# A change to a kernel

A Trainium2 kernel in Tile. Each change is traced through the code before it is run; then its result is given, and at the end why.

## The inputs

From the reference program:

~~~python
kernel_name = 'mk_seq_postln_d1_jaxref_r4_426656'
_drawn_inputs = setup_inputs
def setup_inputs(seed: int=0):
    np.random.seed(seed)
    _w = jnp.asarray
    def _L0_attn_setup():
        import jax, jax.numpy as jnp
        import numpy as np
        from jax import lax
        H = 16
        MB = 16
        LR = 1.0
        ROPE_BASE = 10000.0
        LN_EPS = 1e-05
        def _rotate_half(u):
            u1, u2 = jnp.split(u, 2, axis=-1)
            return jnp.concatenate([-u2, u1], axis=-1)
        key = jax.random.key(seed)
        ks = jax.random.split(key, 4)
        B, S, D = (4, 1024, 512)
        x = jax.random.normal(ks[0], (B, S, D), dtype=jnp.float32)
        scale = 1.0 / np.sqrt(D)
        Wk = jax.random.normal(ks[1], (D, D), dtype=jnp.float32) * scale
        Wv = jax.random.normal(ks[2], (D, D), dtype=jnp.float32) * scale
        Wo = jax.random.normal(ks[3], (D, D), dtype=jnp.float32) * scale
        ln_gamma = jnp.ones((D,), dtype=jnp.float32)
        ln_beta = jnp.zeros((D,), dtype=jnp.float32)
        return {'x': x, 'Wk': Wk, 'Wv': Wv, 'Wo': Wo, 'ln_gamma': ln_gamma, 'ln_beta': ln_beta}
    _L0_attn_in = _L0_attn_setup()
    def _L0_ffn_setup():
        import jax, jax.numpy as jnp
        import numpy as np
        H = 512
        E = 8
        TOPK = 2
        I_MOE = 256
        I_SH = 1024
        def _silu_and_mul(gu):
            g, u = jnp.split(gu, 2, axis=-1)
            return jax.nn.silu(g) * u
        key = jax.random.key(seed)
        ks = jax.random.split(key, 6)
        s = lambda *sh: 1.0 / np.sqrt(sh[-2])
        hidden_states = jax.random.normal(ks[0], (2, 256, H), dtype=jnp.float32)
        w_gate = jax.random.normal(ks[1], (H, E), dtype=jnp.float32) * (1.0 / np.sqrt(H))
        w_gate_up = jax.random.normal(ks[2], (E, H, 2 * I_MOE), dtype=jnp.float32) * (1.0 / np.sqrt(H))
        w_down = jax.random.normal(ks[3], (E, I_MOE, H), dtype=jnp.float32) * (1.0 / np.sqrt(I_MOE))
        w_sh_gate_up = jax.random.normal(ks[4], (H, 2 * I_SH), dtype=jnp.float32) * (1.0 / np.sqrt(H))
        w_sh_down = jax.random.normal(ks[5], (I_SH, H), dtype=jnp.float32) * (1.0 / np.sqrt(I_SH))
        return {'hidden_states': hidden_states, 'w_gate': w_gate, 'w_gate_up': w_gate_up, 'w_down': w_down, 'w_sh_gate_up': w_sh_gate_up, 'w_sh_down': w_sh_down}
    _L0_ffn_in = _L0_ffn_setup()
    _d = {'L0_attn_x': _L0_attn_in['x'], 'L0_attn_Wk': _L0_attn_in['Wk'], 'L0_attn_Wv': _L0_attn_in['Wv'], 'L0_attn_Wo': _L0_attn_in['Wo'], 'L0_attn_ln_gamma': _L0_attn_in['ln_gamma'], 'L0_attn_ln_beta': _L0_attn_in['ln_beta'], 'L0_ffn_w_gate': _L0_ffn_in['w_gate'], 'L0_ffn_w_gate_up': _L0_ffn_in['w_gate_up'], 'L0_ffn_w_down': _L0_ffn_in['w_down'], 'L0_ffn_w_sh_gate_up': _L0_ffn_in['w_sh_gate_up'], 'L0_ffn_w_sh_down': _L0_ffn_in['w_sh_down']}
    _x0 = _d['L0_attn_x']
    _d['L0_attn_x'] = jax.random.normal(jax.random.fold_in(jax.random.key(seed), 1), (4, 512, 512), dtype=_x0.dtype)
    del _x0
    return _d
def setup_inputs(seed=0):
    import zlib
    import numpy as np
    out = dict(_drawn_inputs(seed))
    spreads = {'L0_attn_ln_gamma': (1.0, 0.2), 'L0_attn_ln_beta': (0.0, 0.1)}
    factors = {}
    for name, (base, spread) in spreads.items():
        noise = np.random.default_rng([zlib.crc32(name.encode()), seed]).standard_normal(out[name].shape)
        drawn = base * np.exp(spread * noise) if base else spread * noise
        out[name] = jnp.asarray(drawn.astype(out[name].dtype))
    for name, factor in factors.items():
        out[name] = (out[name] * factor).astype(out[name].dtype)
    return out
~~~

## The kernel

This version passes the check below. Parts that the changes do not touch are left out, as marked.

~~~python
from contextlib import ExitStack
import numpy as np
import concourse.bass as bass
import concourse.tile as tile
from concourse import mybir
from concourse._compat import with_exitstack
from concourse.masks import make_identity
F32 = mybir.dt.float32
F16 = mybir.dt.float16
I32 = mybir.dt.int32
AF = mybir.ActivationFunctionType
ALU = mybir.AluOpType
AX = mybir.AxisListType
PSUM = bass.MemoryType.PSUM
DRAM = bass.MemoryType.DRAM
B, S, D, H, DH, MB = 4, 512, 512, 16, 32, 16
P = 128
NTOK = B * S
NT = NTOK // P
NK = D // P
NE = 8
NI = 256
NSH = 1024
WS = 64.0
LN_EPS = 1e-5
MAGIC = float(0x5F3759DF - (1 << 22))
NS = (2 * NTOK + NE * (P - 1)) // P
@with_exitstack
# ... lines 29 to 35 stand in the diff
    x1d = dram.tile([NTOK, D], F32, name="x1d")
    yd = dram.tile([NTOK, D], F32, name="yd")
    eod = dram.tile([NS * P, D], F32, name="eod")
    sm = ctx.enter_context(tc.tile_pool(name="sm", bufs=4))
    def pool(stack, name, bufs, **kw):
        return stack.enter_context(tc.tile_pool(name=name, bufs=bufs, **kw))
    pg = pool(ctx, "pg", 3, space=PSUM)
    rt = pool(ctx, "rt", 1)
    xr_ = pool(ctx, "xr", 2)
    shw = pool(ctx, "shw", 1)
    xtq = [None] * 4
    xtq[3] = pool(ctx, "xt3", 1)
    low = pool(ctx, "low", 1, side="right")
    xstk = [ExitStack() for _ in range(3)]
    for q in (2, 1, 0):
        xtq[q] = pool(xstk[q], f"xt{q}", 1, side="right")
    ident = const.tile([P, P], F32, name="ident")
    make_identity(nc, ident)
    att = ctx.enter_context(ExitStack())
    ac = pool(att, "ac", 1)
    wk = low.tile([P, NK, 2, D], F16, name="wk", tag="wa")
    wv = low.tile([P, NK, 2, D], F16, name="wv", tag="wb")
    wo = ac.tile([P, NK, 2, D], F16, name="wo")
    wld = att.enter_context(tc.tile_pool(name="wld", bufs=3))
    pw = att.enter_context(tc.tile_pool(name="pw", bufs=1, space=PSUM))
    pu = att.enter_context(tc.tile_pool(name="pu", bufs=1, space=PSUM))
    ld = att.enter_context(tc.tile_pool(name="ld", bufs=2))
    wrk = att.enter_context(tc.tile_pool(name="wrk", bufs=2))
    kv = att.enter_context(tc.tile_pool(name="kv", bufs=2))
    def split_w(pl, hi, lo, src, s=WS, t=None):
        if t is None:
            t = pl.tile([P, D], F32, name="wraw")
        SY.dma_start(t, src)
        A.activation(hi, t, AF.Copy, scale=s)
        V.scalar_tensor_tensor(lo, t, s, hi, ALU.mult, ALU.subtract)
        return t
    def prep_w(dst, src, k, scale, fold=None):
        return split_w(wld, dst[:, k, 0], dst[:, k, 1], src[:, k],
                       scale if fold is None else fold)
    def prod3(ps, lh, ll, w, k, first, last):
# ... lines 76 to 193 stand in the diff
        y = sm.tile([P, 1], F32, name="y")
        V.tensor_scalar(y.bitcast(I32), h.bitcast(I32), -0.5, MAGIC, ALU.mult, ALU.add)
        t = sm.tile([P, 1], F32, name="t")
        for i in range(3):
            V.tensor_tensor(t, y, y, ALU.mult)
            V.tensor_tensor(t, t, h, ALU.mult)
            if i < 2:
                V.scalar_tensor_tensor(y, t, 1.5, y, ALU.subtract, ALU.mult)
            else:
# ... lines 203 to 279 stand in the diff
    NF = NSH // P
    NH = NF // 2
    nsl = [0]
    sps = [pg, pg]
    acc = {}
    def gate_up(q, f, ahl):
        xt = XT[q]
        ps = []
        for half in range(2):
            p_ = sps[0].tile([P, 4 * P], F32, name="g")
            fs = slice(half * NSH + f * P, half * NSH + (f + 1) * P)
            for k in range(NK):
                for i, (a, b) in enumerate(((0, 0), (0, 1), (1, 0))):
                    PE.matmul(p_, wsg[:, k, a, fs], xt[:, k, b],
                              start=(k == 0 and i == 0), stop=(k == NK - 1 and i == 2))
# ... lines 295 to 301 stand in the diff
            A.activation(sg, ps[0], AF.Silu, scale=1.0 / WS)
            V.scalar_tensor_tensor(sg, ps[1], 1.0 / WS, sg, ALU.mult, ALU.mult)
            A.copy(a[:, 0], sg)
            (V if q >= 2 else G).tensor_tensor(a[:, 1], sg, a[:, 0], ALU.subtract)
        ahl[f] = a
    def down(q, hf, ahl):
        last = q == 3 and hf == 1
        p_ = {}
        def part(j, fs):
            cs = slice(j * P, (j + 1) * P)
            if j not in p_:
                p_[j] = sps[1].tile([P, D], F32, name="g")
            for f in fs:
                a = ahl[hf * NH + f]
                prod3(p_[j], a[:, 0, cs], a[:, 1, cs], wsd, hf * NH + f, f == 0, f == NH - 1)
        def finish(j):
            m = 4 * q + j
            if q >= 2:
                x1 = acc[m]
            else:
                x1 = xr_.tile([P, D], F32, name="x1r")
                SY.dma_start(x1, (yd if hf else x1d)[m * P:(m + 1) * P])
            with tc.high_priority():
                V.scalar_tensor_tensor(x1, p_[j], 1.0 / WS, x1, ALU.mult, ALU.add)
            if q >= 2 and hf:
                final_norm(m, x1)
            elif q < 2:
                SY.dma_start(yd[m * P:(m + 1) * P], x1)
        for j in range(4):
            if last and j < 2:
                part(j, range(NH - 1))
                if j == 0:
                    continue
                for jj in range(2):
                    part(jj, [NH - 1])
                    finish(jj)
                continue
            part(j, range(NH // 2))
            yield q, -1
            part(j, range(NH // 2, NH))
            finish(j)
            yield q, -1
    def shared(qs):
        pend = None
        for q in qs:
            ahl = {}
            for f in range(NF):
                yield from gate_up(q, f, ahl)
                if pend is not None:
                    yield from pend
                    pend = None
                if f % NH == NH - 1:
                    pend = down(q, f // NH, ahl)
        yield from pend
# ... lines 356 to 475 stand in the diff
    G.iota(iota_p, pattern=[[P, NT]], base=0, channel_multiplier=1,
           allow_small_or_imprecise_dtypes=True)
    iota_l = rt.tile([P, P], F32, name="iota_l")
    G.iota(iota_l, pattern=[[1, P]], base=0, channel_multiplier=0,
           allow_small_or_imprecise_dtypes=True)
    ones = rt.tile([P, P], F16, name="ones")
    G.memset(ones, 1.0)
    pidx = rt.tile([P, 1], F32, name="pidx")
    G.tensor_copy(pidx, iota_p[:, 0:1])
    tri = rt.tile([P, P], F16, name="tri")
    V.tensor_scalar(tri, iota_l, pidx, None, ALU.is_gt)
    NSP = 40
    TN = NT * NE
    w1 = rt.tile([P, NT], F32, name="w1")
    w2 = rt.tile([P, NT], F32, name="w2")
    s1 = rt.tile([P, NT], I32, name="s1")
    s2 = rt.tile([P, NT], I32, name="s2")
    inv = rt.tile([P, NSP], I32, name="inv")
    etile = rt.tile([P, NSP], I32, name="etile")
    def routing(fill):
        tmp_ = [0]
        def tmp(shape, dt=F32):
            tmp_[0] += 1
            return rtmp.tile(shape, dt, name=f"r{tmp_[0]}")
        def be(t):
            return t.rearrange("p (t o) -> p t o", o=1).to_broadcast([P, NT, NE])
        def bt(t, n=NT):
            return t.rearrange("p (o e) -> p o e", o=1).to_broadcast([P, n, t.shape[-1]])
        ie = iota_l[:, :NE]
        def onehot(l):
            mx = tmp([P, NT])
            V.tensor_reduce(mx, l, AX.X, ALU.max)
            eq = tmp([P, NT, NE])
            V.tensor_tensor(eq, l, be(mx), ALU.is_equal)
            V.scalar_tensor_tensor(eq, eq, -float(NE), bt(ie), ALU.mult, ALU.add)
            mn = tmp([P, NT])
            V.tensor_reduce(mn, eq, AX.X, ALU.min)
            V.tensor_tensor(eq, eq, be(mn), ALU.is_equal)
            return mx, eq
        m1, o1 = onehot(lg)
        l2 = tmp([P, NT, NE])
        V.scalar_tensor_tensor(l2, o1, -1e30, lg, ALU.mult, ALU.add)
        m2, o2 = onehot(l2)
        d = tmp([P, NT])
        V.tensor_tensor(d, m1, m2, ALU.subtract)
        A.activation(d, d, AF.Tanh, scale=0.5)
        V.tensor_scalar(w1, d, 0.5, 0.5, ALU.mult, ALU.add)
        V.tensor_scalar(w2, d, -0.5, 0.5, ALU.mult, ALU.add)
        mm = tmp([P, NT, NE], F16)
        V.tensor_tensor(mm, o1, o2, ALU.add)
        pump(fill, 5)
        rk = pr.tile([P, NT, NE], F32, name="g")
        PE.matmul(rk, tri, mm, start=True, stop=False, skip_group_check=True)
        for j in range(1, NT):
            PE.matmul(rk[:, j:], ones, mm[:, :NT - j], start=False, stop=(j == NT - 1),
                      skip_group_check=True)
        ct = pr.tile([P, NE], F32, name="g")
        for j in range(NT):
            PE.matmul(ct, ones, mm[:, j], start=(j == 0), stop=(j == NT - 1))
        ci = tmp([P, NE], I32)
        V.tensor_copy(ci, ct)
        V.tensor_scalar(ci, ci, P - 1, None, ALU.add)
        V.tensor_scalar(ci, ci, 7, None, ALU.arith_shift_right)
        cum = tmp([P, NE])
        V.tensor_copy(cum, ci)
        t8 = cum
        for sft in (1, 2, 4):
            n8 = tmp([P, NE])
            V.tensor_copy(n8[:, :sft], t8[:, :sft])
            V.tensor_tensor(n8[:, sft:], t8[:, sft:], t8[:, :NE - sft], ALU.add)
            t8 = n8
        base = tmp([P, NE])
        V.tensor_tensor(base, t8, cum, ALU.subtract)
        V.tensor_scalar(base, base, float(P), None, ALU.mult)
        le = tmp([P, NSP, NE])
        V.tensor_tensor(le, bt(t8, NSP),
                        iota_l[:, :NSP].rearrange("p (s o) -> p s o", o=1).to_broadcast([P, NSP, NE]),
                        ALU.is_le)
        ef = tmp([P, NSP])
        V.tensor_reduce(ef, le, AX.X, ALU.add)
        V.tensor_scalar(etile, ef, float(NE - 1), None, ALU.min)
        slot = tmp([P, NT, NE])
        V.tensor_tensor(slot, rk, bt(base), ALU.add)
        pi = pr.tile([P, NSP], F32, name="g")
        prod = tmp([P, NT, NE])
        pump(fill, 2)
        for ch, (o, si) in enumerate(((o1, s1), (o2, s2))):
            V.tensor_tensor(prod, o, slot, ALU.mult)
            sf = tmp([P, NT])
            V.tensor_reduce(sf, prod, AX.X, ALU.add)
            V.tensor_copy(si, sf)
            hi = tmp([P, NT], I32)
            V.tensor_scalar(hi, si, 7, None, ALU.arith_shift_right)
            hf = tmp([P, NT])
            V.tensor_copy(hf, hi)
            lf = tmp([P, NT])
            V.scalar_tensor_tensor(lf, hf, -float(P), sf, ALU.mult, ALU.add)
            for m in range(NT):
                if m % 4 == 0:
                    pump(fill, 2)
                ol = rtmp.tile([P, P], F16, name="ol", bufs=4)
                V.tensor_scalar(ol, iota_l, lf[:, m:m + 1], None, ALU.is_equal)
                oh = rtmp.tile([P, NSP], F16, name="oh", bufs=4)
                V.tensor_scalar(oh, iota_l[:, :NSP], hf[:, m:m + 1], iota_p[:, m:m + 1],
                                ALU.is_equal, ALU.mult)
                PE.matmul(pi, ol, oh, start=(ch == 0 and m == 0), stop=(ch == 1 and m == NT - 1))
        after.clear()
        after["V"] = V.tensor_copy(inv, pi)
    with tc.tile_pool(name="rtmp", bufs=1, side="right") as rtmp:
        routing(gsh)
    wstk = ExitStack()
    wex = pool(wstk, "wex", 1)
    NCH = NK + NI // P
    wea = wex.tile([P, NE, NCH, 2, D], F16, name="wea")
    slots = wea.rearrange("p e k h d -> p (e k) (h d)")
    AHEAD = 8
    with tc.tile_pool(name="wl2", bufs=2) as wl2, behind():
        for i in range(NE * NCH):
            e, k = divmod(i, NCH)
            t = None
            if i < NE * NCH - AHEAD:
                t = slots[:, NE * NCH - AHEAD + i % AHEAD].bitcast(F32)
            split_w(wl2, wea[:, e, k, 0], wea[:, e, k, 1],
                    wgu[e, :, k] if k < NK else wdn[e, :, k - NK], t=t)
    run_to(gsh, 1, 0)
    xstk[0].close()
    for _ in range(4):
        run_to(gsh, 1, NF - 1)
    xstk[1].close()
    regs = []
    rp_stk = ExitStack()
    rp = pool(rp_stk, "rp", 2, side="right")
    ex = {}
    def ex_load(s):
        if s % 8 == 0:
            _, r = nc.values_load_multi_w_load_instructions(
                etile[0:1, s:s + 8], engines=[mybir.EngineType.PE], min_val=0, max_val=NE - 1,
                skip_runtime_bounds_check_because="the minimum with NE - 1 bounds it")
            regs.extend(r)
        xg = rp.tile([P, D], F32, name="xg", bufs=4)
        G.indirect_dma_start(out=xg, out_offset=None, in_=x1d[:, :],
                             in_offset=bass.IndirectOffsetOnAxis(ap=inv[:, s:s + 1], axis=0))
        ex[s] = xg
    def ex_t(s):
        xg = ex[s]
        tp = pr.tile([P, NK, P], F32, name="g")
        for k in range(NK):
            PE.transpose(tp[:, k], xg[:, k * P:(k + 1) * P], ident)
        xh = rp.tile([P, 2, NK, P], F16, name="xgh")
        A.copy(xh[:, 0], tp)
        V.tensor_tensor(xh[:, 1], tp, xh[:, 0], ALU.subtract)
        ex[s] = xh
    def ex_up(s, part):
        e = bass.ds(regs[s], 1)
        if part == 0:
            ex[s] = (ex[s], pr.tile([P, 2 * NI], F32, name="g"))
        xh, gu = ex[s]
        for k in range(2 * part, 2 * part + 2):
            for i, (a, b) in enumerate(((0, 0), (0, 1), (1, 0))):
                PE.matmul(gu, xh[:, a, k], wea[:, e, k, b, :], start=(k == 0 and i == 0),
                          stop=(k == NK - 1 and i == 2))
        if part == 0:
            return
        sg = rp.tile([P, NI], F32, name="sge")
        A.activation(sg, gu[:, :NI], AF.Silu, scale=1.0 / WS)
        V.scalar_tensor_tensor(sg, gu[:, NI:], 1.0 / WS, sg, ALU.mult, ALU.mult)
        ex[s] = sg
    def ex_at(s):
        sg = ex[s]
        ta = pg.tile([P, 2, P], F32, name="g")
        for k in range(2):
            PE.transpose(ta[:, k], sg[:, k * P:(k + 1) * P], ident)
        ah = rp.tile([P, 2, 2, P], F16, name="ah")
        A.copy(ah[:, 0], ta)
        V.tensor_tensor(ah[:, 1], ta, ah[:, 0], ALU.subtract)
        ex[s] = ah
    def ex_dn(s):
        e = bass.ds(regs[s], 1)
        ah = ex.pop(s)
        eo = pg.tile([P, D], F32, name="g")
        for k in range(2):
            for i, (a, b) in enumerate(((0, 0), (0, 1), (1, 0))):
                PE.matmul(eo, ah[:, a, k], wea[:, e, NK + k, b, :], start=(k == 0 and i == 0),
                          stop=(k == 1 and i == 2))
        es = rp.tile([P, D], F32, name="es")
        A.activation(es, eo, AF.Copy, scale=1.0 / WS)
        SY.dma_start(eod[s * P:(s + 1) * P], es)
    def ok(s):
        return 0 <= s < NS
    g3 = shared([2, 3])
    for s in range(-4, NS + 1):
# ... lines 667 to 670 left out
        elif s == NS:
            pump(g3, 2)
# ... lines 673 to 676 left out
        elif s == NS:
            pump(g3, 2)
        if ok(s + 1):
            ex_t(s + 1)
        if s == 0:
            pump(gsh, 99)
        if ok(s - 1):
            ex_dn(s - 1)
    rp_stk.close()
    wstk.close()
    fin = pool(ctx, "fin", 4)
    def combine(m, y, src):
        e1 = fin.tile([P, D], F32, name="e1")
        G.indirect_dma_start(out=e1, out_offset=None, in_=eod[:, :],
                             in_offset=bass.IndirectOffsetOnAxis(ap=s1[:, m:m + 1], axis=0))
        e2 = fin.tile([P, D], F32, name="e2")
        G.indirect_dma_start(out=e2, out_offset=None, in_=eod[:, :],
                             in_offset=bass.IndirectOffsetOnAxis(ap=s2[:, m:m + 1], axis=0))
        SY.dma_start(y, src[m * P:(m + 1) * P])
        A.activation(e1, e1, AF.Copy, scale=w1[:, m:m + 1])
        V.scalar_tensor_tensor(e1, e2, w2[:, m:m + 1], e1, ALU.mult, ALU.add)
        G.tensor_tensor(y, e1, y, ALU.add)
    def final_norm(m, y):
        st = sm.tile([P, 6], F32, name="st")
        V.bn_stats(st, y)
        mv = sm.tile([P, 2], F32, name="mv")
        V.bn_aggr(mv, st)
        r = rstd(mv)
        nb = sm.tile([P, 1], F32, name="nb")
        V.tensor_scalar(nb, mv[:, 0:1], r, -1.0, ALU.mult, ALU.mult)
        A.activation(y, y, AF.Identity, scale=r, bias=nb)
        SY.dma_start(out[m * P:(m + 1) * P], y)
    for m in range(8, NT):
        acc[m] = fin.tile([P, D], F32, name=f"acc{m}", bufs=1)
        combine(m, acc[m], x1d)
# ... lines 712 to 731 left out
def layout(i):
    x = np.asarray(i["L0_attn_x"]).reshape(B, NT, 2, MB, D)
    xr = np.ascontiguousarray(x.transpose(1, 0, 3, 2, 4).reshape(NTOK, D))
    xT = np.ascontiguousarray(xr.reshape(NT, P, NK, P).transpose(0, 3, 2, 1))
# ... lines 736 to 766 left out
~~~

## The check

Each version is built for the chip and then run in the instruction-level simulator with its race detector on. The run must end, and the outputs must be finite and agree with the reference within bounds. A version can fail by a data race, a semaphore race, a deadlock, NaN or inf, wrong values, a read of memory that it has not written, or a refusal by the build. The simulator fills memory that was never written with NaN and refuses most reads of bytes that still belong to an earlier tile. Tile gives a tile its slot at its first write; tiles of one tag take their slots in the order in which the code first writes them, while other ready work may be reordered; a deadlock over slots is found when the kernel is built.

## Change 1, to the kernel above

~~~diff
--- before.py
+++ after.py
@@ -29,7 +29,10 @@
 def fused(ctx, tc, x, xT, wkT, wvT, woT, gamma, beta, cosT, sinT, wg, wgu, wdn,
           shg, shd, out, dbg=None):
     nc = tc.nc
-    ctx.enter_context(tc.manual_schedule(engines={mybir.EngineType.PE}))
+    ET = mybir.EngineType
+    pinned = ctx.enter_context(ExitStack())
+    pinned.enter_context(tc.manual_schedule(
+        engines={ET.PE, ET.DVE, ET.Activation, ET.Pool, ET.SP}))
     V, A, G, PE, SY = nc.vector, nc.scalar, nc.gpsimd, nc.tensor, nc.sync
     const = ctx.enter_context(tc.tile_pool(name="const", bufs=1))
     dram = ctx.enter_context(tc.tile_pool(name="dram", bufs=1, space=DRAM))
@@ -76,118 +79,254 @@
         PE.matmul(ps, lh, w[:, k, 0], start=first, stop=False)
         PE.matmul(ps, lh, w[:, k, 1], start=False, stop=False)
         PE.matmul(ps, ll, w[:, k, 0], start=False, stop=last)
-    kT, kn, vs, vfs = {}, {}, {}, {}
-    pj = {}
-    def load_x(m, eng=G):
-        xt = ld.tile([P, NK, P], F32, name="xt")
-        SY.dma_start(xt, xT[m])
-        xh = wrk.tile([P, NK, P], F16, name="xh")
-        A.copy(xh, xt)
-        xl = wrk.tile([P, NK, P], F16, name="xl")
-        eng.tensor_tensor(xl, xt, xh, ALU.subtract)
-        pj[m] = [xh, xl, None, None]
-    def proj_k(m, part):
-        st = pj[m]
-        if part == 0:
-            st[2] = pg.tile([P, D], F32, name="g")
-        kp = st[2]
-        for k in range(2 * part, 2 * part + 2):
-            prod3(kp, st[0][:, k], st[1][:, k], wk, k, k == 0, k == NK - 1)
-        if part == 0:
-            return
-        kp3 = kp.rearrange("p (h d) -> p h d", d=DH)
-        t1 = wrk.tile([P, H, DH], F32, name="t1")
-        t2 = wrk.tile([P, H, DH], F32, name="t2", bufs=1)
+    ev = []
+    def at(t, fn, *a):
+        ev.append((t, len(ev), fn, a))
+    def run_events():
+        for _, _, fn, a in sorted(ev, key=lambda e: e[:2]):
+            fn(*a)
+        ev.clear()
+    S = [dict() for _ in range(NT)]
+    PER = 16.15
+    C1 = 1.0 / WS
+    def tile_events(m, o):
+        d = S[m]
+        def load():
+            d["xt"] = ld.tile([P, NK, P], F32, name="xt")
+            SY.dma_start(d["xt"], xT[m])
+        def xh():
+            d["xh"] = wrk.tile([P, NK, P], F16, name="xh")
+            A.copy(d["xh"], d["xt"])
+        def xl():
+            d["xl"] = wrk.tile([P, NK, P], F16, name="xl")
+            (V if m == 0 else G).tensor_tensor(d["xl"], d["xt"], d["xh"], ALU.subtract)
+        def k_mm(part):
+            if part == 0:
+                d["kp"] = pg.tile([P, D], F32, name="g")
+            for k in range(2 * part, 2 * part + 2):
+                prod3(d["kp"], d["xh"][:, k], d["xl"][:, k], wk, k, k == 0, k == NK - 1)
+        def v_mm(part):
+            if part == 0:
+                d["vp"] = pg.tile([P, D], F32, name="g")
+            for k in range(2 * part, 2 * part + 2):
+                prod3(d["vp"], d["xh"][:, k], d["xl"][:, k], wv, k, k == 0, k == NK - 1)
         hf = DH // 2
-        V.tensor_tensor(t1, kp3, cosb[:, m:m + 1].to_broadcast([P, H, DH]), ALU.mult)
-        V.tensor_tensor(t2[:, :, :hf], kp3[:, :, hf:],
-                        sinb[:, m:m + 1, :hf].to_broadcast([P, H, hf]), ALU.mult)
-        V.tensor_tensor(t2[:, :, hf:], kp3[:, :, :hf],
-                        sinb[:, m:m + 1, hf:].to_broadcast([P, H, hf]), ALU.mult)
-        kf = t1.rearrange("p h d -> p (h d)")
-        G.tensor_tensor(kf, kf, t2.rearrange("p h d -> p (h d)"), ALU.add)
-        khl = wrk.tile([P, 2, D], F16, name="khl")
-        A.copy(khl[:, 0], kf)
-        G.tensor_tensor(khl[:, 1], kf, khl[:, 0], ALU.subtract)
-        st[3] = (kf, khl)
-    def proj_v(m):
-        st = pj[m]
-        vp = pg.tile([P, D], F32, name="g")
-        for k in range(NK):
-            prod3(vp, st[0][:, k], st[1][:, k], wv, k, k == 0, k == NK - 1)
-        vf = kv.tile([P, D], F32, name="vf", bufs=3)
-        A.activation(vf, vp, AF.Copy, scale=1.0 / WS)
-        vh = kv.tile([P, 2, D], F16, name="vh")
-        A.copy(vh[:, 0], vf)
-        G.tensor_tensor(vh[:, 1], vf, vh[:, 0], ALU.subtract)
-        vs[m], vfs[m] = vh, vf
-    def k_t(m):
-        kf, khl = pj[m][3]
-        k2 = kv.tile([P, 2, 2, D], F16, name="k2")
-        for c in range(2):
-            for u in range(2):
-                SY.dma_start(k2[u:P:2, c], khl[c:P:2])
-        tp = pg.tile([P, NK, P], F32, name="g")
-        for k in range(NK):
-            PE.transpose(tp[:, k], kf[:, k * P:(k + 1) * P], ident)
-        kt2 = kv.tile([P, 2, NK, P], F32, name="kt2")
-        tpv = tp.rearrange("p k (j c) -> p k j c", c=2)
-        for c in range(2):
-            A.activation(kt2[:, c].rearrange("p k (j u) -> p k j u", u=2),
+        def rope1():
+            d["t1"] = wrk.tile([P, H, DH], F32, name="t1")
+            kp3 = d["kp"].rearrange("p (h d) -> p h d", d=DH)
+            V.tensor_tensor(d["t1"], kp3, cosb[:, m:m + 1].to_broadcast([P, H, DH]), ALU.mult)
+        def rope2(i):
+            if i == 0:
+                d["t2"] = wrk.tile([P, H, DH], F32, name="t2", bufs=1)
+            kp3 = d["kp"].rearrange("p (h d) -> p h d", d=DH)
+            a, b = slice(i * hf, (i + 1) * hf), slice((1 - i) * hf, (2 - i) * hf)
+            V.tensor_tensor(d["t2"][:, :, a], kp3[:, :, b],
+                            sinb[:, m:m + 1, a].to_broadcast([P, H, hf]), ALU.mult)
+        def kadd():
+            d["kf"] = d["t1"].rearrange("p h d -> p (h d)")
+            G.tensor_tensor(d["kf"], d["kf"], d["t2"].rearrange("p h d -> p (h d)"), ALU.add)
+        def khi():
+            d["khl"] = wrk.tile([P, 2, D], F16, name="khl")
+            A.copy(d["khl"][:, 0], d["kf"])
+        def klo():
+            G.tensor_tensor(d["khl"][:, 1], d["kf"], d["khl"][:, 0], ALU.subtract)
+        def kdup():
+            d["k2"] = kv.tile([P, 2, 2, D], F16, name="k2")
+            for c in range(2):
+                for u in range(2):
+                    SY.dma_start(d["k2"][u:P:2, c], d["khl"][c:P:2])
+        def ktr():
+            d["tp"] = pg.tile([P, NK, P], F32, name="g")
+            for k in range(NK):
+                PE.transpose(d["tp"][:, k], d["kf"][:, k * P:(k + 1) * P], ident)
+        def kt2(c):
+            if c == 0:
+                d["kt2"] = kv.tile([P, 2, NK, P], F32, name="kt2")
+            tpv = d["tp"].rearrange("p k (j c) -> p k j c", c=2)
+            A.activation(d["kt2"][:, c].rearrange("p k (j u) -> p k j u", u=2),
                          tpv[:, :, :, c:c + 1].to_broadcast([P, NK, P // 2, 2]),
                          AF.Copy, scale=-1.0)
-        kT[m], kn[m] = kt2, k2
-    zt = {}
-    ups = {}
-    def ch_v(m, c):
-        with tc.high_priority():
-            up = pu.tile([P, D], F32, name="up")
-            ups[m, c] = up
-            PE.matmul(up, dup[c], vs[m][:, 0], start=True, stop=False, skip_group_check=True)
-            PE.matmul(up, dup[c], vs[m][:, 1], start=False, stop=False, skip_group_check=True)
-    xxs = {}
-    after = {}
-    def behind():
-        st = ExitStack()
-        for i in after.values():
-            st.enter_context(tc.issue_after(i.ins))
-        return st
-    def ch_u(m, c):
-        up, kt2 = ups[m, c], kT[m]
-        with tc.high_priority():
+        def vfull():
+            d["vf"] = kv.tile([P, D], F32, name="vf", bufs=3)
+            A.activation(d["vf"], d["vp"], AF.Copy, scale=C1)
+        def vhi():
+            d["vh"] = kv.tile([P, 2, D], F16, name="vh")
+            A.copy(d["vh"][:, 0], d["vf"])
+        def vlo():
+            G.tensor_tensor(d["vh"][:, 1], d["vf"], d["vh"][:, 0], ALU.subtract)
+        def ch_v(c):
+            d["up"] = pu.tile([P, D], F32, name="up")
+            for hl in range(2):
+                PE.matmul(d["up"], dup[c], d["vh"][:, hl], start=(hl == 0), stop=False,
+                          skip_group_check=True)
+        def ch_u(c):
             for g in range(NK):
                 for b in range(B):
-                    PE.matmul(up[32 * b:32 * b + 32, g * P:(g + 1) * P],
-                              kt2[:, c, g, 32 * b:32 * b + 32], wbd[:, b, g],
+                    PE.matmul(d["up"][32 * b:32 * b + 32, g * P:(g + 1) * P],
+                              d["kt2"][:, c, g, 32 * b:32 * b + 32], wbd[:, b, g],
                               start=False, stop=(g == NK - 1), tile_position=(0, 32 * b),
                               skip_group_check=True)
-            uh = wrk.tile([P, D], F16, name="uh")
-            after["A"] = A.copy(uh, up)
-            xx = wrk.tile([P, D], F16, name="xx")
-            after["V"] = V.scalar_tensor_tensor(xx, uh, nodd, up, ALU.mult, ALU.add)
-            xxs[m, c] = xx
-        z = vfs[m]
-        zt[m] = z
-        V.scalar_tensor_tensor(z, up, nmask[c], z, ALU.mult, ALU.add)
-    def ch_g(m, c):
-        xx, k2 = xxs[m, c], kn[m]
-        with tc.high_priority():
+        def ch_uh():
+            d["uh"] = wrk.tile([P, D], F16, name="uh")
+            A.copy(d["uh"], d["up"])
+        def ch_x():
+            d["xx"] = wrk.tile([P, D], F16, name="xx")
+            V.scalar_tensor_tensor(d["xx"], d["uh"], nodd, d["up"], ALU.mult, ALU.add)
+        def ch_z(c):
+            V.scalar_tensor_tensor(d["vf"], d["up"], nmask[c], d["vf"], ALU.mult, ALU.add)
+        def ch_g(c):
             for hl in range(2):
                 for g in range(NK):
                     for b in range(B):
                         r = slice(32 * b, 32 * b + 32)
                         q = slice(g * P, (g + 1) * P)
-                        PE.matmul(wps[:, b, g], k2[r, c, hl, q], xx[r, q],
+                        PE.matmul(wps[:, b, g], d["k2"][r, c, hl, q], d["xx"][r, q],
                                   start=False, stop=(hl == 1), tile_position=(32 * b, 0),
                                   skip_group_check=True)
-            for i in range(4):
-                r = slice(32 * i, 32 * i + 32)
-                dst = wbd[r].rearrange("p b k q -> p (b k) q")[:, :, r]
-                src = wps[r].rearrange("p b k q -> p (b k) q")[:, :, r]
-                if i != 1:
-                    A.activation(dst, src, AF.Copy, scale=2.0 / (MB * DH))
-                else:
-                    V.tensor_scalar(dst, src, 2.0 / (MB * DH), None, ALU.mult)
+        def ch_w(i, eng):
+            r = slice(32 * i, 32 * i + 32)
+            dst = wbd[r].rearrange("p b k q -> p (b k) q")[:, :, r]
+            src = wps[r].rearrange("p b k q -> p (b k) q")[:, :, r]
+            if eng is A:
+                A.activation(dst, src, AF.Copy, scale=2.0 / (MB * DH))
+            else:
+                V.tensor_scalar(dst, src, 2.0 / (MB * DH), None, ALU.mult)
+        def ztr():
+            d["tp"] = pg.tile([P, NK, P], F32, name="g")
+            for k in range(NK):
+                PE.transpose(d["tp"][:, k], d["zn"][:, k * P:(k + 1) * P], ident)
+        def zhi():
+            d["zh"] = wrk.tile([P, NK, P], F16, name="zh")
+            A.copy(d["zh"], d["tp"])
+        def zlo():
+            d["zl"] = wrk.tile([P, NK, P], F16, name="zl")
+            V.tensor_tensor(d["zl"], d["tp"], d["zh"], ALU.subtract)
+        def xload():
+            d["xn"] = ld.tile([P, D], F32, name="xn")
+            SY.dma_start(d["xn"], x[m * P:(m + 1) * P])
+        def xbias():
+            d["xb"] = wrk.tile([P, D], F32, name="xb")
+            G.tensor_tensor(d["xb"], d["xn"], bo, ALU.add)
+        def wo_mm(part):
+            if part == 0:
+                d["op"] = pg.tile([P, D], F32, name="g")
+            for k in range(2 * part, 2 * part + 2):
+                prod3(d["op"], d["zh"][:, k], d["zl"][:, k], wo, k, k == 0, k == NK - 1)
+        def resid():
+            V.scalar_tensor_tensor(d["xb"], d["op"], C1, d["xb"], ALU.mult, ALU.add)
+        def zn_tile():
+            d["zn"] = wrk.tile([P, D], F32, name="zn")
+            return d["zn"]
+        def store():
+            SY.dma_start(x1d[m * P:(m + 1) * P], d["xb"])
+            if dbg is not None:
+                SY.dma_start(dbg[m * P:(m + 1) * P], d["xb"])
+        qt, j = divmod(m, 4)
+        cs = slice(j * P, (j + 1) * P)
+        def xtr():
+            if j == 0:
+                XT[qt] = xtq[qt].tile([P, NK, 2, 4 * P], F16, name="xt1")
+            d["tp"] = pg.tile([P, NK, P], F32, name="g")
+            for k in range(NK):
+                PE.transpose(d["tp"][:, k], d["xb"][:, k * P:(k + 1) * P], ident)
+        def xthi():
+            A.copy(XT[qt][:, :, 0, cs], d["tp"])
+        def xtlo():
+            V.tensor_tensor(XT[qt][:, :, 1, cs], d["tp"], XT[qt][:, :, 0, cs], ALU.subtract)
+        def lg_mm():
+            d["lp"] = pg.tile([P, NE], F32, name="g")
+            for k in range(NK):
+                prod3(d["lp"], XT[qt][:, k, 0, cs], XT[qt][:, k, 1, cs], wgs, k,
+                      k == 0, k == NK - 1)
+        def lg_out():
+            A.activation(lg[:, m], d["lp"], AF.Copy, scale=C1)
+        at(o - 30.0, load)
+        at(o - 20.3, xh)
+        at(o - 19.8, xl)
+        at(o - 17.4, k_mm, 0)
+        at(o - 15.0, k_mm, 1)
+        at(o - 12.9, rope1)
+        at(o - 12.3, rope2, 0)
+        at(o - 12.0, rope2, 1)
+        at(o - 11.6, kadd)
+        at(o - 9.6, khi)
+        at(o - 9.0, klo)
+        at(o - 7.9, kdup)
+        at(o - 10.7, v_mm, 0)
+        at(o - 9.4, v_mm, 1)
+        at(o - 8.0, vfull)
+        at(o - 7.5, vhi)
+        at(o - 7.0, vlo)
+        at(o - 6.97, ktr)
+        at(o - 6.3, kt2, 0)
+        at(o - 5.8, kt2, 1)
+        for c, t0 in ((0, o), (1, o + 8.0)):
+            at(t0 - 3.0, ch_v, c)
+            at(t0, ch_u, c)
+            at(t0 + 1.35, ch_uh)
+            at(t0 + 1.95, ch_x)
+            at(t0 + 2.61, ch_z, c)
+            if m < NT - 1 or c == 0:
+                at(t0 + 3.2, ch_g, c)
+                at(t0 + 5.15, ch_w, 0, A)
+                at(t0 + 5.16, ch_w, 1, V)
+                at(t0 + 5.65, ch_w, 2, A)
+                at(t0 + 6.1, ch_w, 3, A)
+        e = (NT - 1) * PER
+        late = {NT - 3: dict(xtr=e + 11.8, lg=e + 14.9),
+                NT - 2: dict(wa=e + 9.3, wb=e + 10.5, re=e + 12.0, l2=e + 14.9, xtr=e + 19.6, lg=e + 27.0),
+                NT - 1: dict(l1=e + 11.35, ztr=e + 15.0, zh=e + 15.5, zl=e + 16.0, xb=e + 12.0,
+                             wa=e + 17.5, wb=e + 18.8, re=e + 20.3, l2=e + 21.0, xtr=e + 25.0,
+                             lg=e + 27.5)}.get(m, {})
+        tm = dict(l1=o + 13.9, ztr=o + 18.6, zh=o + 19.25, zl=o + 20.7, xb=o + 26.4, wa=o + 25.7,
+                  wb=o + 29.7, re=o + 31.3, l2=o + 38.0, xtr=o + 43.2, lg=o + 51.4)
+        tm.update(late)
+        norm(tm["l1"], lambda: d["vf"], zn_tile)
+        at(tm["ztr"], ztr)
+        at(tm["zh"], zhi)
+        at(tm["zl"], zlo)
+        at(o + 10.0, xload)
+        at(tm["xb"], xbias)
+        at(tm["wa"], wo_mm, 0)
+        at(tm["wb"], wo_mm, 1)
+        at(tm["re"], resid)
+        norm(tm["l2"], lambda: d["xb"], lambda: d["xb"])
+        at(tm["l2"] + 3.3, store)
+        at(tm["xtr"], xtr)
+        at(tm["xtr"] + 0.6, xthi)
+        at(tm["xtr"] + 1.1, xtlo)
+        at(tm["lg"], lg_mm)
+        at(tm["lg"] + 0.4, lg_out)
+    def norm(t, src, dst):
+        w = {}
+        def stats():
+            st = sm.tile([P, 6], F32, name="st")
+            V.bn_stats(st, src())
+            w["mv"] = sm.tile([P, 2], F32, name="mv")
+            V.bn_aggr(w["mv"], st)
+        def seed():
+            w["h"] = sm.tile([P, 1], F32, name="h")
+            V.tensor_scalar(w["h"], w["mv"][:, 1:2], LN_EPS, 0.5, ALU.add, ALU.mult)
+            w["y"] = sm.tile([P, 1], F32, name="y")
+            V.tensor_scalar(w["y"].bitcast(I32), w["h"].bitcast(I32), -0.5, MAGIC,
+                            ALU.mult, ALU.add)
+            w["t"] = sm.tile([P, 1], F32, name="t")
+        def step(i):
+            h, y, t_ = w["h"], w["y"], w["t"]
+            V.tensor_tensor(t_, y, y, ALU.mult)
+            V.tensor_tensor(t_, t_, h, ALU.mult)
+            if i < 2:
+                V.scalar_tensor_tensor(y, t_, 1.5, y, ALU.subtract, ALU.mult)
+            else:
+                V.tensor_scalar(t_, t_, -1.0, 1.5, ALU.mult, ALU.add)
+                V.tensor_tensor(y, y, t_, ALU.mult)
+        def apply():
+            V.tensor_scalar(dst(), src(), w["mv"][:, 0:1], w["y"], ALU.subtract, ALU.mult)
+        at(t, stats)
+        at(t + 0.75, seed)
+        for i in range(3):
+            at(t + 1.15 + 0.5 * i, step, i)
+        at(t + 2.9, apply)
     def rstd(mv):
         h = sm.tile([P, 1], F32, name="h")
         V.tensor_scalar(h, mv[:, 1:2], LN_EPS, 0.5, ALU.add, ALU.mult)
@@ -203,77 +342,26 @@
                 V.tensor_scalar(t, t, -1.0, 1.5, ALU.mult, ALU.add)
                 V.tensor_tensor(y, y, t, ALU.mult)
         return y
-    def norm(dst, src):
-        st = sm.tile([P, 6], F32, name="st")
-        V.bn_stats(st, src)
-        mv = sm.tile([P, 2], F32, name="mv")
-        V.bn_aggr(mv, st)
-        y = rstd(mv)
-        V.tensor_scalar(dst, src, mv[:, 0:1], y, ALU.subtract, ALU.mult)
-    def transpose_hl(src, hi, lo):
-        tp = pg.tile([P, NK, P], F32, name="g")
-        for k in range(NK):
-            PE.transpose(tp[:, k], src[:, k * P:(k + 1) * P], ident)
-        A.copy(hi, tp)
-        V.tensor_tensor(lo, tp, hi, ALU.subtract)
-    ps_ = {}
-    def ln1(m):
-        zn = wrk.tile([P, D], F32, name="zn")
-        norm(zn, zt[m])
-        ps_[m] = [zn]
-    def z_t(m):
-        zh = wrk.tile([P, NK, P], F16, name="zh")
-        zl = wrk.tile([P, NK, P], F16, name="zl")
-        transpose_hl(ps_[m][0], zh, zl)
-        xn = ld.tile([P, D], F32, name="xn")
-        SY.dma_start(xn, x[m * P:(m + 1) * P])
-        xb = wrk.tile([P, D], F32, name="xb")
-        G.tensor_tensor(xb, xn, bo, ALU.add)
-        ps_[m] = [zh, zl, xb, None]
-    def wo_mm(m, part):
-        st = ps_[m]
-        if part == 0:
-            st[3] = pg.tile([P, D], F32, name="g")
-        zh, zl, xb, op = st
-        for k in range(2 * part, 2 * part + 2):
-            prod3(op, zh[:, k], zl[:, k], wo, k, k == 0, k == NK - 1)
-        if part == 0:
-            return
-        V.scalar_tensor_tensor(xb, op, 1.0 / WS, xb, ALU.mult, ALU.add)
-        norm(xb, xb)
-        SY.dma_start(x1d[m * P:(m + 1) * P], xb)
-        if dbg is not None:
-            SY.dma_start(dbg[m * P:(m + 1) * P], xb)
-    def x1_t(m):
-        x1 = ps_[m][2]
-        q, j = divmod(m, 4)
-        if j == 0:
-            XT[q] = xtq[q].tile([P, NK, 2, 4 * P], F16, name="xt1")
-        cs = slice(j * P, (j + 1) * P)
-        transpose_hl(x1, XT[q][:, :, 0, cs], XT[q][:, :, 1, cs])
-    def logits(m):
-        q, j = divmod(m, 4)
-        cs = slice(j * P, (j + 1) * P)
-        lp = pg.tile([P, NE], F32, name="g")
-        for k in range(NK):
-            prod3(lp, XT[q][:, k, 0, cs], XT[q][:, k, 1, cs], wgs, k, k == 0, k == NK - 1)
-        A.activation(lg[:, m], lp, AF.Copy, scale=1.0 / WS)
+    after = {}
+    def behind():
+        st = ExitStack()
+        for i in after.values():
+            st.enter_context(tc.issue_after(i.ins))
+        return st
     XT = [None] * 4
     lg = rt.tile([P, NT, NE], F32, name="lg")
     wgs = ac.tile([P, NK, 2, NE], F16, name="wgs")
     wgr = ac.tile([P, NK, NE], F32, name="wgr")
-    SY.dma_start(wgr, wg)
-    A.activation(wgs[:, :, 0], wgr, AF.Copy, scale=WS)
-    V.scalar_tensor_tensor(wgs[:, :, 1], wgr, WS, wgs[:, :, 0], ALU.mult, ALU.subtract)
     wsg = shw.tile([P, NK, 2, 2 * NSH], F16, name="wsg")
     wsd = shw.tile([P, NSH // P, 2, D], F16, name="wsd")
-    def prep_shared(i):
+    def prep_shared(i, t):
         if i < 16:
             k, j = divmod(i, 4)
             cs = slice(j * D, (j + 1) * D)
-            split_w(wld, wsg[:, k, 0, cs], wsg[:, k, 1, cs], shg[:, k, cs])
+            hi, lo, src = wsg[:, k, 0, cs], wsg[:, k, 1, cs], shg[:, k, cs]
         else:
-            split_w(wld, wsd[:, i - 16, 0], wsd[:, i - 16, 1], shd[:, i - 16])
+            hi, lo, src = wsd[:, i - 16, 0], wsd[:, i - 16, 1], shd[:, i - 16]
+        at(t, split_w, wld, hi, lo, src)
     def pump(gen, n):
         for _ in range(n):
             next(gen, None)
@@ -295,7 +383,7 @@
                 if k % 2:
                     yield q, f
             ps.append(p_)
-        sg = shb[:, f % 2]
+        sg = sh_["b"][:, f % 2]
         a = ring[nsl[0] % 5]
         nsl[0] += 1
         with tc.high_priority():
@@ -356,120 +444,91 @@
     def run_to(gen, q, f):
         while next(gen) != (q, f):
             pass
-    load_x(0, V)
-    for k in range(NK):
-        prep_w(wk, wkT, k, WS)
+    def prep4(dst, src):
+        for k in range(NK):
+            prep_w(dst, src, k, WS)
     cosb = ac.tile([P, NT, DH], F32, name="cosb")
-    SY.dma_start(cosb, cosT)
     sinb = ac.tile([P, NT, DH], F32, name="sinb")
-    SY.dma_start(sinb, sinT)
-    proj_k(0, 0)
-    proj_k(0, 1)
-    for k in range(NK):
-        prep_w(wv, wvT, k, WS)
-    load_x(1)
-    proj_v(0)
     ident16 = const.tile([P, P], F16, name="ident16")
-    V.tensor_copy(ident16, ident)
-    pair = ident.rearrange("p (j u) -> p j u", u=2)
     nodd = const.tile([P, 1], F32, name="nodd")
-    V.tensor_reduce(nodd, pair[:, :, 1], AX.X, ALU.add, negate=True)
     nevn = const.tile([P, 1], F32, name="nevn")
-    V.tensor_scalar(nevn, nodd, -1.0, -1.0, ALU.mult, ALU.add)
     nmask = (nevn, nodd)
-    dup = []
-    for c in range(2):
-        t = const.tile([P, P // 2, 2], F16, name=f"dup{c}")
-        V.tensor_copy(t, pair[:, :, c:c + 1].to_broadcast([P, P // 2, 2]))
-        dup.append(t.rearrange("p j u -> p (j u)"))
+    dup_ = [const.tile([P, P // 2, 2], F16, name=f"dup{c}") for c in range(2)]
+    dup = [t.rearrange("p j u -> p (j u)") for t in dup_]
     wbd = ac.tile([P, B, NK, P], F32, name="wbd")
-    for b in range(B):
-        V.tensor_copy(wbd[:, b], ident.rearrange("p (k q) -> p k q", k=1).to_broadcast([P, NK, P]))
     cid = ac.tile([P, NK, P], F16, name="cid")
-    V.tensor_scalar(cid, ident.rearrange("p (k q) -> p k q", k=1).to_broadcast([P, NK, P]),
-                    float(MB * DH // 2), None, ALU.mult)
     wps = pw.tile([P, B, NK, P], F32, name="wps")
-    for b in range(B):
-        PE.matmul(wps[:, b], ident16, cid, start=True, stop=True, skip_group_check=True)
-    k_t(0)
-    proj_k(1, 0)
-    ch_v(0, 0)
     gam = ac.tile([P, NK], F32, name="gam")
-    SY.dma_start(gam, gamma)
     gam64 = ac.tile([P, NK], F32, name="gam64")
-    V.tensor_scalar(gam64, gam, WS, None, ALU.mult)
     bet = ac.tile([P, NK], F32, name="bet")
-    SY.dma_start(bet, beta)
     bo = ac.tile([P, D], F32, name="bo")
     ball = ac.tile([P, NK, P], F32, name="ball")
-    V.tensor_copy(ball, bet.rearrange("p (k o) -> p k o", o=1).to_broadcast([P, NK, P]))
+    def load_tables():
+        SY.dma_start(cosb, cosT)
+        SY.dma_start(sinb, sinT)
+    def setup():
+        idk = ident.rearrange("p (k q) -> p k q", k=1).to_broadcast([P, NK, P])
+        V.tensor_copy(ident16, ident)
+        V.tensor_scalar(cid, idk, float(MB * DH // 2), None, ALU.mult)
+        pair = ident.rearrange("p (j u) -> p j u", u=2)
+        V.tensor_reduce(nodd, pair[:, :, 1], AX.X, ALU.add, negate=True)
+        V.tensor_scalar(nevn, nodd, -1.0, -1.0, ALU.mult, ALU.add)
+        for c in range(2):
+            V.tensor_copy(dup_[c], pair[:, :, c:c + 1].to_broadcast([P, P // 2, 2]))
+        for b in range(B):
+            V.tensor_copy(wbd[:, b], idk)
+    def init_w():
+        for b in range(B):
+            PE.matmul(wps[:, b], ident16, cid, start=True, stop=True, skip_group_check=True)
+    wraw = {}
+    def prep_wo(k):
+        if k == 0:
+            SY.dma_start(gam, gamma)
+            SY.dma_start(bet, beta)
+            V.tensor_scalar(gam64, gam, WS, None, ALU.mult)
+            V.tensor_copy(ball, bet.rearrange("p (k o) -> p k o", o=1).to_broadcast([P, NK, P]))
+        wraw[k] = prep_w(wo, woT, k, None, gam64[:, k:k + 1])
     def bias():
         bp = pg.tile([P, D], F32, name="g")
         for k in range(NK):
-            wraw = prep_w(wo, woT, k, None, gam64[:, k:k + 1])
-            PE.matmul(bp, ball[:, k], wraw, start=(k == 0), stop=(k == NK - 1))
+            PE.matmul(bp, ball[:, k], wraw[k], start=(k == 0), stop=(k == NK - 1))
         A.copy(bo, bp)
-    gsh = None
+    def prep_router():
+        SY.dma_start(wgr, wg)
+        A.activation(wgs[:, :, 0], wgr, AF.Copy, scale=WS)
+        V.scalar_tensor_tensor(wgs[:, :, 1], wgr, WS, wgs[:, :, 0], ALU.mult, ALU.subtract)
+    end = (NT - 1) * PER
     for m in range(NT):
-        if m + 2 < NT:
-            load_x(m + 2)
-        ch_u(m, 0)
-        if m + 1 < NT:
-            proj_k(m + 1, 1)
-        else:
-            pump(gsh, 1)
-        if m >= 1:
-            z_t(m - 1)
-        if m >= 3:
-            logits(m - 3)
-        ch_g(m, 0)
-        ch_v(m, 1)
-        if m + 1 < NT:
-            proj_v(m + 1)
-        else:
-            pump(gsh, 2)
-        ch_u(m, 1)
-        ln1(m)
-        if m + 1 < NT:
-            k_t(m + 1)
-        if m >= 1:
-            wo_mm(m - 1, 0)
-        if m >= 2:
-            x1_t(m - 2)
-        if m + 1 < NT:
-            ch_g(m, 1)
-            ch_v(m + 1, 0)
-        if m == 0:
-            bias()
-        if m >= 1:
-            wo_mm(m - 1, 1)
-        if m + 2 < NT:
-            proj_k(m + 2, 0)
-        elif gsh is None:
+        tile_events(m, m * PER)
+    at(-19.5, prep4, wk, wkT)
+    at(-19.4, load_tables)
+    at(-14.0, prep4, wv, wvT)
+    at(-11.0, setup)
+    at(-4.0, init_w)
+    for k in range(NK):
+        at(5.9 + 0.1 * k, prep_wo, k)
+    at(9.8, bias)
+    at(24.0, prep_router)
+    for i in range(24):
+        prep_shared(i, PER * (2 + i // 2) + (7.2, 8.7)[i % 2])
+    sh_ = {}
+    def pump_shared(first=False):
+        if first:
             sha = low.tile([P, 4, 2, 4 * P], F16, name="sha", tag="wa")
-            shb = low.tile([P, 4, 4 * P], F32, name="shb", tag="wb")
-            ring = [sha[:, i] for i in range(4)]
-            ring.append(shb[:, 2].bitcast(F16).rearrange("p (a n) -> p a n", a=2))
-            gsh = shared([0, 1])
-            pump(gsh, 1)
-        if 2 <= m < 14:
-            with behind():
-                prep_shared(2 * (m - 2))
-                prep_shared(2 * (m - 2) + 1)
-    m = NT - 1
-    pump(gsh, 3)
-    logits(m - 2)
-    x1_t(m - 1)
-    z_t(m)
-    pump(gsh, 2)
-    wo_mm(m, 0)
-    wo_mm(m, 1)
-    logits(m - 1)
-    pump(gsh, 5)
-    x1_t(m)
-    pump(gsh, 2)
-    logits(m)
+            sh_["b"] = low.tile([P, 4, 4 * P], F32, name="shb", tag="wb")
+            ring.extend(sha[:, i] for i in range(4))
+            ring.append(sh_["b"][:, 2].bitcast(F16).rearrange("p (a n) -> p a n", a=2))
+            sh_["g"] = shared([0, 1])
+        next(sh_["g"])
+    ring = []
+    at(end - 1.25, pump_shared, True)
+    for t in (1.3, 5.5, 6.8, 12.3, 13.6, 15.5, 16.2, 20.2, 21.5, 22.8, 24.1, 26.0):
+        at(end + t, pump_shared)
+    run_events()
+    gsh = sh_["g"]
     att.close()
+    pinned.close()
+    pinned.enter_context(tc.manual_schedule(engines={ET.PE}))
     pr = pool(ctx, "pr", 5, space=PSUM)
     sps[0] = pr
     iota_p = rt.tile([P, NT], F32, name="iota_p")
~~~

### Trace

1. Hunks in order.
- Prologue: `manual_schedule` now pins PE, DVE, Activation, Pool and SP, through the stack `pinned`.
- Attention helpers become closures queued by `at(t, fn)` and traced by `run_events` in sorted order. Pools touched: `ld`, `wrk`, `kv`, `pu`, `pg` (tag "g", 3 PSUM banks), `sm`, and `XT`.
- `norm` is split into events. `behind` moves, and `prep_shared` becomes an event.
- `gate_up` reads `sh_["b"]`.
- Main loop: replaced by event times with `PER = 16.15`. `pump_shared` is placed at thirteen times. Afterwards only PE is pinned.

2. Names. `ring = []` and `sh_` are bound before `run_events()`. The first pump fills `ring` with 4 + 1 entries, which matches `nsl[0] % 5`. `XT`, `lg`, `wgs`, `wsg` and `cosb` are all bound before any closure runs.

3. Is anything read before it is written?
- `prep4(wk)` at -19.5 precedes `k_mm` at -17.4. `wv` at -14 precedes -10.7, and the tables at -19.4 precede `rope1` at -12.9.
- `setup` at -11 precedes `init_w` at -4 and `ch_v` at -3. `bias` at 9.8 precedes `xbias` at 26.4. The router weights at 24 precede logits at 51.4.
- The last `prep_shared` is at 13·16.15 + 8.7 = 218.65, before the first pump at 241.
- Every read follows its write in the trace.

4. SBUF slots, for a middle tile at offset o.
- `xh` lives -20.3 to -9.4, and tile m+2 writes it at +12.
- `k2` lives -7.9 to 11.2, next use 24.4. `vf` (3 slots) lives -8 to 16.8, next 40.45.
- `xb` lives 26.4 to 43.2, next 58.7. `t2` (1 slot) lives -12.3 to -11.6, next 3.85.
- `up` (1 slot): `ch_z` at 2.61 precedes `ch_v` at 5, and `ch_z` at 10.61 precedes the next tile's `ch_v` at 13.15.
- `sha` takes the slot of `wk`, whose last read is at end-15. Each reuse follows the old tile's last read.

5. `wraw` has three slots. `prep_wo` fills four tiles at 5.9 to 6.2, and `bias` reads them on PE only at 9.8. Does the fourth DMA close a cycle?
- It waits for bias matmul k=0. ACT and DVE stall behind it, since the event at 6.2 uses both.
- PE before 9.8 runs `v_mm(1)` at 6.75, `ch_u(0,1)` at 8.0 and `ktr(1)` at 9.18. These need `ch_w` (at most 6.1) and `kadd(1)` (4.55), all ahead of 6.2.
- "g" holds `vp` and `tp` of tile 1, so `bp` gets the third bank. Matmul k=0 can run and frees the slot. There is no cycle.

6. "g" banks in steady state, modulo 16.15: `kp` 14.9 to 4.15, z `tp` 2.45 to 4.55, `lp` 2.95 to 3.35, `vp` 5.45 to 8.15, k `tp` 9.18 to 10.35, `op` 9.55 to 15.15, x `tp` 10.9 to 12.0. The maximum is three, which fits.

7. "g" banks at the end, relative to e = end. `gate_up` yields at k=1 and k=3 of each half, four yields per f. Its evacuation is traced on the fifth resume.
- Pair f=0: allocated at -1.25 and 5.5, evacuated in the pump at 12.3.
- Pair f=1: allocated at 12.3 and 15.5, evacuated in the pump at 20.2.
- `op` of tile 14 lives 9.3 to 12.0, and `op` of tile 15 lives 17.5 to 20.3.
- x `tp` of tile 13 starts at 11.8, and that of tile 14 at 19.6.

8. At 11.8 three banks are held (f=0 pair, `op` 14) and `xtr(13)` wants a fourth. `resid(14)` at 12.0 on DVE needs only earlier PE work, and `xthi(13)` is at 12.4, after the pump at 12.3. PE merely waits.

9. At 19.6 the f=1 pair and `op` 15 hold all three banks, and `xtr(14)` wants one. What can free a bank?
- `resid(15)` at 20.3 on DVE.
- The pump at 20.2: `A.activation(sg, ps[0], AF.Silu...)`, then `V.scalar_tensor_tensor(sg, ps[1]...)`, which reads `sg`.
- But `at(tm["xtr"] + 0.6, xthi)` also gives 20.2. Which comes first on ACT?

10. The sort key decides, so the floats are worked out.
- 16.15 lies 0.4·2^-48 below its decimal value. Times 15 that is 6·2^-48 below 242.25, which rounds to 242.25 - 2^-45.
- Take u = 2^-44, the spacing above 256. e + 19.6: 0.85/u ends in .6; less 0.475 it ends in .125 and rounds down to 261 + 14953358137753u.
- Adding 0.6 (10555311626649.6u) gives 25508669764402.6, rounded to …403, which is 262 + 7916483719987u.
- end + 20.2: 7916483719987.2 - 0.5125 = …986.69, rounded to 262 + 7916483719987u.
- The keys are equal. `len(ev)` breaks the tie: `tile_events` was queued before the pumps, so `xthi(14)` comes first.

11. Pinned orders therefore read:
- PE: `wo_mm(15,1)` at 18.8, then `xtr(14)`, which waits for a "g" bank.
- ACT: `xthi(14)`, which waits for `xtr(14)`, then Silu of f=1.
- DVE: the `sg` multiply, which waits for Silu, then `resid(15)`.

Bank f=1 half 0 is freed by Silu, half 1 by the multiply, and `op` 15 by `resid(15)`. All three stand behind `xthi(14)`, which stands behind the wanted bank. The cycle is closed. The Trainium skill's PSUM page gives eight banks per partition; `wps` takes four, `up` one and `pg` three, so no spare exists.

12. Can `tc.high_priority()` in `gate_up` lift Silu ahead? ACT and DVE are inside `manual_schedule`, read here as keeping the trace order. The Trainium skill does not say. This is the one escape.

13. Remaining places. At 26.0 the f=2 pair is evacuated, with x `tp` of 15 (25.0 to 26.1) as the third bank. `lp` at 27.0 and 27.5 fits. `sm` never has more than two norms alive per tag, against four slots.

14. Weighing. Values, initialisation and SBUF slots hold. The bank cycle near end+20 involves three in-order queues and one tag with three slots, on every schedule that keeps trace order. The forecast is a deadlock over slots, found at build.

Verdict before the run: it deadlocks (chance of passing: 10 in 100).

### Result

The version deadlocked.

~~~text
DeadlockException: Deadlock detected!
Tile x1r_4956 (needed by I-4957, InstDMACopy from kernel.py::411) is waiting for a slot of tag 'x1r' (without tag= or offset=, a tile's tag is its name) of pool 'xr' (bufs=2); all of that tag's slots are held by x1r_4882, x1r_4919.
Tile g_4583 (needed by I-4584, InstMatmult from kernel.py::231) is waiting for a slot of tag 'g' (without tag= or offset=, a tile's tag is its name) of pool 'pg' (bufs=3); all of that tag's slots are held by g_4486, g_4538, g_4568.
If the tiles on a line above must be live at the same time, raise bufs= for their tag or give some of them another tag.
  line 822, in kernel: with tile.TileContext(nc) as tc:
~~~

## Trying a fix

Steps 9 to 11 found this fault. `g_4583`, wanted by `I-4584`, is the "g" tile of `xtr(14)`; `g_4486` and `g_4538` are the f=1 pair, `g_4568` is `op` of tile 15. `x1r_4956` is downstream. The Silu must precede `xthi(14)` on ACT, without the tie at end+20.2.

~~~diff
--- before.py
+++ after.py
@@ -523,5 +523,5 @@
     ring = []
     at(end - 1.25, pump_shared, True)
-    for t in (1.3, 5.5, 6.8, 12.3, 13.6, 15.5, 16.2, 20.2, 21.5, 22.8, 24.1, 26.0):
+    for t in (1.3, 5.5, 6.8, 12.3, 13.6, 15.5, 16.2, 20.1, 21.5, 22.8, 24.1, 26.0):
         at(end + t, pump_shared)
     run_events()
~~~

At 20.1 ACT holds the Silu ahead of `xthi(14)`. The Silu needs only f=1 matmuls, issued before `xtr(14)`, so it frees a bank for that transpose; the multiply frees the next for f=2, and `resid(15)` the third. Bank counts stay at three to the end. The risk left is a second fault, such as a race or a wait in the unpinned part, hidden behind this build failure. Chance of passing: 77 in 100.

The patched version passed the check.

The pass confirms the cause: one event time moved by 0.1 opens the cycle, and the `x1r` line went with it. The patch cures the fault for the check; it was not run on a chip. It gives up nothing of the change, though `A.copy(a[:, 0], sg)` now also precedes `xthi(14)` on ACT. `gate_up` still reads both halves on its fifth resume, the other place to mend.

## Why change 1 failed

The rule comes from the message and the code: when all three slots of tag "g" are held, at least one of them must have a release that does not wait, through data or through the order of a pinned engine, for the tile that wants a slot. Here the Silu stood behind `xthi(14)` on ACT, the multiply needed the Silu, and `resid(15)` stood behind the multiply on DVE. Before the change only PE was in `manual_schedule`; ACT and DVE could take ready work in another order, so a Silu whose matmuls were done need not stand behind a copy that waited for PE.

On a chip. The build stops while the instructions are being ordered, so no program exists and nothing reaches a chip.

The trace in hindsight. The forecast was right. Step 11 decided it, resting on the bank ledger of steps 7 and 9 and the tie in step 10; recounted, both keys come to 262 + 7916483719987u, and `tile_events` is queued first. The patched version breaks that tie and passes.

Step 12 left open whether `tc.high_priority()` inside `manual_schedule` lifts the Silu. The result settles it for this build: it did not lift the Silu clear of the cycle. The trace did not foresee the `x1r` line, which lies downstream. It named no second fault, and the pass shows none for the check; the cycle candidates of steps 5 and 8 do not become cycles, as those steps say.

To carry over. When engines are pinned to trace order, list for each slot tag which events take a slot and which release it. Wherever a tile finds all slots held, check that at least one holder can be released without that tile. Follow both the order on each pinned engine and the data that passes between engines. Where two event times come out equal, the queueing order decides. With the reading engines pinned to trace order, a generator that defers a PSUM read to its next resume holds the bank until that resume.
